# A change to a kernel

A Trainium2 kernel in Tile for eight cores. Each change is traced through the code before it is run; then its result is given, and at the end why.

## The inputs

From the reference program:

~~~python
kernel_name = 'mk_conv_seq_d2_conv_nchw512_f4ee38'
~~~

The reference program's inputs, by name, type and shape, before any split over the cores:

~~~text
x: bfloat16 [8, 512, 32, 32]
L0_conv_gn_weight: bfloat16 [512]
L0_conv_gn_bias: bfloat16 [512]
L0_conv_w_qkv: bfloat16 [1536, 512]
L0_conv_b_qkv: bfloat16 [1536]
L0_conv_w_proj: bfloat16 [512, 512]
L0_conv_b_proj: bfloat16 [512]
L1_conv_gamma: bfloat16 [512]
L1_conv_beta: bfloat16 [512]
L1_conv_q_w: bfloat16 [512, 512]
L1_conv_q_b: bfloat16 [512]
L1_conv_k_w: bfloat16 [512, 512]
L1_conv_k_b: bfloat16 [512]
L1_conv_v_w: bfloat16 [512, 512]
L1_conv_v_b: bfloat16 [512]
L1_conv_p_w: bfloat16 [512, 512]
L1_conv_p_b: bfloat16 [512]
~~~

## The kernel

This version passes the check below.

~~~python
from collections import deque
from contextlib import ExitStack
from concourse import bass, mybir
from concourse.libnrt import PhysicalAddress, logical_to_physical_core_id
from concourse.kernels.custom_comms.operand import get_peer_info
ET = mybir.EngineType
AF = mybir.ActivationFunctionType
OP = mybir.AluOpType
BF = mybir.dt.bfloat16
F32 = mybir.dt.float32
I32 = mybir.dt.int32
T = 1024
C = 512
LIM_LO = 2.0 ** -40
LIM_HI = 2.0 ** 40
def input_shard_spec():
    eight = ("core_a", "core_b", "hbm")
    return {"x": (eight, None, None, None), "L1_conv_k_w": (None, eight), "L1_conv_p_w": (eight, None)}
def make_identity(nc, t):
    nc.gpsimd.memset(t, 1.0)
    nc.gpsimd.affine_select(out=t, in_=t, pattern=[[-1, 128]], compare_op=OP.is_equal, fill=0.0, base=0, channel_multiplier=1)
def make_blocks(nc, t, size, value):
    n = 128 // size
    v = t.rearrange("p (g i) -> p g i", i=size)
    nc.gpsimd.memset(t, value)
    nc.gpsimd.affine_select(out=v, in_=v, pattern=[[-size, n], [0, size]], compare_op=OP.is_ge, fill=0.0, base=0, channel_multiplier=1)
    nc.gpsimd.affine_select(out=v, in_=v, pattern=[[size, n], [0, size]], compare_op=OP.is_ge, fill=0.0, base=size - 1, channel_multiplier=-1)
def kernel(tc, ins, outs):
    nc = tc.nc
    out = outs[0]
    ov = out.rearrange("b (ct p) h w -> p b ct (h w)", p=128)
    x_d = ins["x"].rearrange("b (ct p) h w -> p (b ct) (h w)", p=128)
    CH = 256
    NCH = T // CH
    with ExitStack() as es:
        const = es.enter_context(tc.tile_pool(name="const", bufs=1))
        work = es.enter_context(tc.tile_pool(name="work", bufs=1))
        pp = es.enter_context(tc.tile_pool(name="pp", bufs=2))
        pc = es.enter_context(tc.tile_pool(name="pc", bufs=2))
        small = es.enter_context(tc.tile_pool(name="small", bufs=4))
        psS = es.enter_context(tc.tile_pool(name="psS", bufs=3, space=bass.MemoryType.PSUM))
        psM = es.enter_context(tc.tile_pool(name="psM", bufs=2, space=bass.MemoryType.PSUM))
        es.enter_context(tc.manual_schedule(engines={ET.PE, ET.DVE, ET.Activation}))
        x = work.tile([128, 4, T], BF, name="x")
        for ct in range(4):
            (nc.sync if ct % 2 == 0 else nc.scalar).dma_start(out=x[:, ct], in_=x_d[:, ct])
        bq = ins["L0_conv_b_qkv"].rearrange("(hp h2 three j) -> three hp h2 j", h2=2, three=3, j=64)
        GW, GB, BQ, BP, GAM, BET, QB, VB2, PB, BV = range(10)
        names = {GW: "L0_conv_gn_weight", GB: "L0_conv_gn_bias", BP: "L0_conv_b_proj", GAM: "L1_conv_gamma", BET: "L1_conv_beta",
                 QB: "L1_conv_q_b", VB2: "L1_conv_v_b", PB: "L1_conv_p_b"}
        rows_a = const.tile([12, 128], BF, name="rows_a")
        rows_b = const.tile([28, 128], BF, name="rows_b")
        def load_vec(eng, i):
            dst = rows_a[4 * i:4 * i + 4, :] if i < 3 else rows_b[4 * i - 12:4 * i - 8, :]
            if i in names:
                eng.dma_start(out=dst, in_=ins[names[i]].rearrange("(a b) -> a b", b=128))
            else:
                eng.dma_start(out=dst.rearrange("a (h2 j) -> a h2 j", h2=2), in_=bq[0 if i == BQ else 2])
        for i in (GW, GB, BQ):
            load_vec(nc.sync, i)
        wr = [work.tile([128, 4, C], BF, name=f"wr{k}") for k in range(3)]
        wsrc = ins["L0_conv_w_qkv"].rearrange("(hp h2 three j) c -> three h2 j hp c", h2=2, three=3, j=64)
        for k in range(3):
            for h2 in range(2):
                nc.sync.dma_start(out=wr[k][64 * h2:64 * h2 + 64], in_=wsrc[k, h2])
        wks = work.tile([128, 4, 64], BF, name="wks")
        wps = work.tile([64, C], BF, name="wps")
        def load_w(name):
            t = work.tile([128, 4, C], BF, name="r_" + name)
            nc.sync.dma_start(out=t[:], in_=ins[name].rearrange("(ot p) c -> p ot c", p=128))
            return t
        w_qr = load_w("L1_conv_q_w")
        nc.sync.dma_start(out=wks[:], in_=ins["L1_conv_k_w"].rearrange("(ot p) c -> p ot c", p=128))
        nc.sync.dma_start(out=wps[:], in_=ins["L1_conv_p_w"][:, :])
        w_vr = load_w("L1_conv_v_w")
        w_pr = load_w("L0_conv_w_proj")
        for i in (BET, GAM, QB, VB2, BV, BP, PB):
            load_vec(nc.sync, i)
        warm = const.tile([128, 512], BF, name="warm")
        nc.vector.memset(warm[:], 0.0)
        warmx = const.tile([128, 1], F32, name="warmx")
        nc.scalar.activation(warmx[:], warm[:, 0:1], AF.Exp)
        ident = const.tile([128, 128], BF, name="ident")
        make_identity(nc, ident[:])
        m16 = const.tile([128, 128], F32, name="m16")
        make_blocks(nc, m16[:], 16, 1.0 / 16)
        mhalf = const.tile([128, 4], F32, name="mhalf")
        nc.gpsimd.memset(mhalf[:], -0.5)
        m64 = const.tile([128, 128], F32, name="m64")
        make_blocks(nc, m64[:], 64, 1.0 / 64 / T)
        ones = const.tile([128, 128], BF, name="ones")
        nc.gpsimd.memset(ones[:], 1.0)
        mine = const.tile([128, 640], BF, name="mine")
        nc.gpsimd.memset(mine[:, 512:640], 0.0)
        vt = [work.tile([128, 8, 65], BF, name=f"vt{i}") for i in range(8)]
        for sb in range(8):
            nc.gpsimd.memset(vt[sb][:, :, 64:65], 1.0)
        def spin(n):
            ps = psS.tile([128, 512], F32, tag="S", name="spin")
            for i in range(n):
                nc.tensor.matmul(ps[:], lhsT=warm[:, 0:128], rhs=warm[:], start=True, stop=True)
        spin(15)
        def flip_w(src, dst, ot, act=False):
            ps = psM.tile([128, 4, 128], BF, tag="m", name="tps")
            for ct in range(4):
                nc.tensor.transpose(ps[:, ct], src[:, ot, ct * 128:(ct + 1) * 128], ident[:])
            if act:
                nc.scalar.copy(dst[:, :, ot * 128:(ot + 1) * 128], ps[:])
            else:
                nc.vector.tensor_copy(dst[:, :, ot * 128:(ot + 1) * 128], ps[:])
        def affine(st, w, b):
            g = psM.tile([128, 4, 2], F32, tag="m", name="gps")
            gf = g[:].rearrange("p a b -> p (a b)")
            nc.tensor.matmul(gf, lhsT=m16[:], rhs=st[:].rearrange("p a b -> p (a b)"), start=True, stop=True)
            nc.tensor.transpose(vps[:], rows_a[:], ident[:12, :12])
            var = small.tile([128, 4], F32, name="var")
            gs = small.tile([128, 4, 2], F32, name="gs")
            nc.vector.tensor_copy(gs[:], g[:])
            nc.vector.tensor_tensor(var[:], gs[:, :, 0], gs[:, :, 0], OP.mult)
            nc.vector.tensor_tensor(var[:], gs[:, :, 1], var[:], OP.subtract)
            rs = small.tile([128, 4], F32, name="rs")
            nc.vector.tensor_scalar(var[:], in0=var[:], scalar1=0.0, scalar2=1e-5, op0=OP.max, op1=OP.add)
            nc.gpsimd.tensor_tensor(rs[:], var[:], mhalf[:, 0:4], OP.pow)
            nc.vector.tensor_copy(va[:].rearrange("p a b -> p (a b)"), vps[:])
            a = small.tile([128, 4], F32, name="a_g1")
            d = small.tile([128, 4], F32, name="d_g1")
            mw = small.tile([128, 4], F32, name="mw")
            nc.vector.tensor_tensor(mw[:], gs[:, :, 0], w, OP.mult)
            nc.vector.tensor_tensor(a[:], rs[:], w, OP.mult)
            nc.vector.tensor_tensor(d[:], rs[:], mw[:], OP.mult)
            nc.vector.tensor_tensor(d[:], b, d[:], OP.subtract)
            return a, d
        st1 = const.tile([128, 4, 2], F32, name="st1")
        junk = work.tile([128, T], BF, name="junk")
        va = const.tile([128, 3, 4], F32, name="va")
        vps = psM.tile([128, 12], BF, tag="m", name="vps")
        nc.scalar.activation(junk[:], x[:, 1], AF.Identity, scale=1.0 / T, accum_out=st1[:, 1, 0:1])
        nc.scalar.activation(junk[:], x[:, 1], AF.Square, scale=1.0 / 32, accum_out=st1[:, 1, 1:2])
        half3 = small.tile([128, 2], F32, name="half3")
        nc.scalar.activation(junk[:, 0:512], x[:, 3, 0:512], AF.Identity, scale=1.0 / T, accum_out=half3[:, 0:1])
        nc.scalar.activation(junk[:, 0:512], x[:, 3, 0:512], AF.Square, scale=1.0 / 32, accum_out=half3[:, 1:2])
        bs = {ct: small.tile([128, 2, 6], F32, name=f"bs{ct}") for ct in (0, 2, 3)}
        ag = {ct: small.tile([128, 2], F32, name=f"ag{ct}") for ct in (0, 2, 3)}
        m2 = small.tile([128, 1], F32, name="m2")
        def bn(ct, k):
            nc.vector.bn_stats(bs[ct][:, k], x[:, ct, k * 512:(k + 1) * 512])
        def agg(ct):
            nc.vector.bn_aggr(ag[ct][:], bs[ct][:].rearrange("p a b -> p (a b)"))
        def moments(ct):
            nc.vector.tensor_copy(st1[:, ct, 0:1], ag[ct][:, 0:1])
            nc.vector.scalar_tensor_tensor(st1[:, ct, 1:2], in0=ag[ct][:, 0:1], scalar=ag[ct][:, 0:1], in1=ag[ct][:, 1:2], op0=OP.mult, op1=OP.add)
        bn(0, 0)
        bn(0, 1)
        bn(2, 0)
        agg(0)
        bn(2, 1)
        moments(0)
        nc.vector.bn_stats(bs[3][:, 0], x[:, 3, 512:1024])
        agg(2)
        nc.vector.bn_aggr(ag[3][:], bs[3][:, 0])
        moments(2)
        nc.vector.scalar_tensor_tensor(m2[:], in0=ag[3][:, 0:1], scalar=ag[3][:, 0:1], in1=ag[3][:, 1:2], op0=OP.mult, op1=OP.add)
        nc.vector.scalar_tensor_tensor(st1[:, 3, 0:1], in0=ag[3][:, 0:1], scalar=0.5, in1=half3[:, 0:1], op0=OP.mult, op1=OP.add)
        nc.vector.scalar_tensor_tensor(st1[:, 3, 1:2], in0=m2[:], scalar=0.5, in1=half3[:, 1:2], op0=OP.mult, op1=OP.add)
        wT = [work.tile([128, 4, C], BF, name=f"wT{k}") for k in range(3)]
        a1, d1 = affine(st1, va[:, GW], va[:, GB])
        flip_w(wr[0], wT[0], 0, act=True)
        flip_w(wr[1], wT[1], 0, act=True)
        flip_w(wr[0], wT[0], 1, act=True)
        flip_w(wr[1], wT[1], 1, act=True)
        spin(3)
        h = work.tile([128, 4, T], BF, name="h")
        for ct in range(3):
            nc.vector.tensor_scalar(h[:, ct], in0=x[:, ct], scalar1=a1[:, ct:ct + 1], scalar2=d1[:, ct:ct + 1], op0=OP.mult, op1=OP.add)
        nc.scalar.activation(h[:, 3], x[:, 3], AF.Identity, scale=a1[:, 3:4], bias=d1[:, 3:4])
        q = [work.tile([128, T], BF, name=f"q{i}") for i in range(4)]
        k_ = [work.tile([128, T], BF, name=f"k{i}") for i in range(4)]
        aT = work.tile([128, 8, C], BF, name="aT")
        a_ = work.tile([128, 4, T], BF, name="a_")
        rall = const.tile([128, 72], F32, name="rall")
        rl0 = rall[:, 0:64].rearrange("p (a b) -> p a b", b=4)
        rl1 = rall[:, 64:72].rearrange("p (a b) -> p a b", b=2)
        rls = []
        def qk_half(hp, w, th):
            dst = (q if w == 0 else k_)[hp]
            ps = psM.tile([128, 512], F32, tag="m", name="qps")
            for ct in range(4):
                nc.tensor.matmul(ps[:], lhsT=wT[w][:, ct, hp * 128:(hp + 1) * 128], rhs=h[:, ct, th * 512:(th + 1) * 512], start=ct == 0, stop=ct == 3)
            if w == 1 and hp == 0:
                nc.scalar.copy(dst[:, th * 512:(th + 1) * 512], ps[:])
            elif w == 1:
                nc.vector.tensor_copy(dst[:, th * 512:(th + 1) * 512], ps[:])
            else:
                nc.vector.tensor_scalar(dst[:, th * 512:(th + 1) * 512], in0=ps[:], scalar1=va[:, BQ, hp:hp + 1], scalar2=None, op0=OP.add)
        def v_proj(sb):
            ps = psM.tile([128, 512], F32, tag="m", name="vps2")
            for ct in range(4):
                nc.tensor.matmul(ps[:], lhsT=h[:, ct, sb * 128:(sb + 1) * 128], rhs=wT[2][:, ct], start=ct == 0, stop=ct == 3)
            nc.vector.tensor_copy(vt[sb][:, :, 0:64], ps[:].rearrange("p (a b) -> p a b", b=64))
        def scores(hp, P, sb):
            for th in range(2):
                S = psS.tile([128, 2, 512], F32, tag="S", name="S")
                for e in range(2):
                    nc.tensor.matmul(S[:, e], lhsT=k_[hp][64 * e:64 * e + 64, sb * 128:(sb + 1) * 128],
                                     rhs=q[hp][64 * e:64 * e + 64, th * 512:(th + 1) * 512], start=True, stop=True)
                nc.scalar.activation(P[:, :, sb, th * 512:(th + 1) * 512], S[:], AF.Exp, scale=0.125)
        def attend(hp, P, e, half):
            head = 2 * hp + e
            ps = psM.tile([128, 4, 65], F32, tag="m", name="avps")
            for i in range(4):
                tb = half * 4 + i
                for sb in range(8):
                    nc.tensor.matmul(ps[:, i], lhsT=P[:, e, sb, tb * 128:(tb + 1) * 128], rhs=vt[sb][:, head], start=sb == 0, stop=sb == 7)
            r = rl0[:, 2 * head + half]
            nc.vector.reciprocal(r, ps[:, :, 64])
            nc.vector.tensor_tensor(aT[:, half * 4:half * 4 + 4, head * 64:head * 64 + 64], ps[:, :, 0:64],
                                    r.unsqueeze(2).broadcast_to([128, 4, 64]), OP.mult)
        def flip(hp, half):
            tp = psM.tile([128, 512], BF, tag="m", name="atp")
            for i in range(4):
                nc.tensor.transpose(tp[:, i * 128:(i + 1) * 128], aT[:, half * 4 + i, hp * 128:(hp + 1) * 128], ident[:])
            nc.vector.tensor_copy(a_[:, hp, half * 512:(half + 1) * 512], tp[:])
        wpT = work.tile([128, 4, C], BF, name="wpT")
        every = work.tile([128, 8, 640], BF, name="every")
        M = work.tile([128, 4, C], BF, name="M", tag="wr0")
        brow = const.tile([1, 2, C], BF, name="brow")
        vec = const.tile([128, 7, 4], F32, name="vec")
        vecb = const.tile([128, 7, 4], BF, name="vecb")
        raw = const.tile([128, 2, 4, 64], BF, name="raw")
        wpsT = const.tile([128, 4, 64], BF, name="wpsT")
        def vectors():
            ps = psM.tile([128, 28], BF, tag="m", name="vps2")
            nc.tensor.transpose(ps[:], rows_b[:], ident[:28, :28])
            nc.vector.tensor_copy(vec[:].rearrange("p a b -> p (a b)"), ps[:])
            nc.vector.tensor_copy(vecb[:].rearrange("p a b -> p (a b)"), ps[:])
        def col(i):
            return vec[:, i - 3]
        def colb(i, ct):
            return vecb[:, i - 3, ct:ct + 1]
        def flip_p():
            ps = psM.tile([128, 4, 64], BF, tag="m", name="pps")
            for mt in range(4):
                nc.tensor.transpose(ps[:, mt], wps[:, mt * 128:(mt + 1) * 128], ident[:64, :64])
            nc.vector.tensor_copy(wpsT[:], ps[:])
        def fold(i, l, r):
            ps = psM.tile([128, 4, 64], F32, tag="m", name="fps")
            for cb in range(4):
                for ot in range(4):
                    nc.tensor.matmul(ps[:, cb], lhsT=l[:, ot, cb * 128:(cb + 1) * 128], rhs=r[:, ot], start=ot == 0, stop=ot == 3)
            nc.vector.tensor_copy(raw[:, i], ps[:])
            nc.vector.tensor_tensor(mine[:, 256 * i:256 * i + 256].rearrange("p (a b) -> p a b", b=64), ps[:],
                                    col(GAM).unsqueeze(2).broadcast_to([128, 4, 64]), OP.mult)
        def fold_bias():
            ps = psM.tile([1, 2, 64], F32, tag="m", name="rps")
            for i, (b, w) in enumerate(((QB, wks), (VB2, wpsT))):
                for ct in range(4):
                    nc.tensor.matmul(ps[:, i], lhsT=colb(b, ct), rhs=w[:, ct], start=ct == 0, stop=False)
                for ct in range(4):
                    nc.tensor.matmul(ps[:, i], lhsT=colb(BET, ct), rhs=raw[:, i, ct], start=False, stop=ct == 3)
            nc.vector.tensor_copy(mine[0:1, 512:640], ps[:].rearrange("p a b -> p (a b)"))
        def gather():
            with tc.collective(replica_groups=[list(range(8))], shared_outs=[every[:]], sems=1) as cg:
                cg.remote_dma_broadcast_einops(every[:], mine[:], remote_sem=cg.sems[0], repeat="R p f -> S p R f")
                cg.wait_inc(cg.sems[0], 16, acquire=[every[:]])
        b0 = const.tile([128, 4], F32, name="b0")
        b1 = const.tile([128, 4], F32, name="b1")
        ub = const.tile([128, 4], F32, name="ub")
        def carried():
            ps = psM.tile([128, 4], F32, tag="m", name="bps")
            for ob in range(4):
                for ct in range(4):
                    nc.tensor.matmul(ps[:, ob:ob + 1], lhsT=wpT[:, ct, ob * 128:(ob + 1) * 128], rhs=colb(BV, ct), start=ct == 0, stop=ct == 3)
            nc.vector.tensor_tensor(b0[:], ps[:], col(BP), OP.add)
        def spread():
            nc.gpsimd.tensor_copy(M[:].rearrange("p ct (r i) -> p r ct i", i=64), every[:, :, 0:256].rearrange("p r (ct i) -> p r ct i", i=64))
            nc.gpsimd.tensor_copy(brow[:].rearrange("p b (r i) -> p r b i", i=64), every[0:1, :, 512:640].rearrange("p r (b i) -> p r b i", i=64))
        def gathered_bias():
            ps = psM.tile([128, 2, 4], F32, tag="m", name="gbps")
            for i in range(2):
                for cb in range(4):
                    nc.tensor.matmul(ps[:, i, cb:cb + 1], lhsT=brow[:, i, cb * 128:(cb + 1) * 128], rhs=ones[0:1, 0:1], start=True, stop=True)
            nc.vector.tensor_tensor(ub[:], ps[:, 0], col(GAM), OP.mult)
            nc.vector.tensor_tensor(b1[:], ps[:, 1], col(PB), OP.add)
        for w in range(2):
            for th in range(2):
                qk_half(0, w, th)
        qk = lambda hp: [(1.05, lambda w=w, th=th: qk_half(hp, w, th)) for w in range(2) for th in range(2)]
        av = lambda hp, e, half: (1.1, lambda: attend(hp, P[hp], e, half))
        fl = lambda hp, half: (0.3, lambda: flip(hp, half))
        fw = lambda k, ot: (0.25, lambda: flip_w(wr[k], wT[k], ot))
        fp = lambda ot: (0.25, lambda: flip_w(w_pr, wpT, ot))
        vp = [(1.05, lambda sb=sb: v_proj(sb)) for sb in range(8)]
        P = [None] * 4
        q1, q2, q3 = qk(1), qk(2), qk(3)
        fill = {
            0: [q1[0], fw(2, 0), q1[1], fw(2, 1), q1[2], fw(2, 2), q1[3], fw(2, 3)] + vp,
            1: [av(0, 0, 0), fw(0, 2), av(0, 1, 0), fw(1, 2), av(0, 0, 1), fl(0, 0), av(0, 1, 1), q2[0], fl(0, 1)] + q2[1:],
            2: [av(1, 0, 0), fw(0, 3), av(1, 1, 0), fw(1, 3), av(1, 0, 1), fl(1, 0), av(1, 1, 1), q3[0], fl(1, 1)] + q3[1:],
            3: [(0.1, vectors), av(2, 0, 0), (0.25, flip_p), (0.6, lambda: fold(0, w_qr, wks)), av(2, 1, 0), fp(0), (0.6, lambda: fold(1, w_vr, wpsT)),
                av(2, 0, 1), fl(2, 0), fp(1), av(2, 1, 1), (0.3, fold_bias), (0.0, gather), fp(2), fl(2, 1), fp(3), (0.0, spread), (0.4, carried)],
        }
        for hp in range(4):
            P[hp] = pp.tile([128, 2, 8, T], BF, tag="P", name="P")
            todo, total, done = deque(fill[hp]), sum(c for c, _ in fill[hp]), 0.0
            for sb in range(8):
                scores(hp, P[hp], sb)
                while todo and done + todo[0][0] / 2 <= total * (sb + 1) / 8 + 1e-6:
                    done += todo[0][0]
                    todo.popleft()[1]()
            while todo:
                todo.popleft()[1]()
        x1 = work.tile([128, 4, T], BF, name="x1")
        xb = work.tile([128, 4, T], BF, name="xb", tag="x")
        h2 = work.tile([128, 4, T], BF, name="h2", tag="h")
        u = work.tile([128, 4, T], BF, name="u", tag="aT")
        sAB = const.tile([128, 4, 2, 2], F32, name="sAB")
        pr = {}
        def proj(ob, th, cts):
            if (ob, th) not in pr:
                pr[ob, th] = psS.tile([128, 2, 512], F32, tag="S", name="pps")
                pr[ob + 1, th] = pr[ob, th][:, 1]
                pr[ob, th] = pr[ob, th][:, 0]
            for ct in cts:
                nc.tensor.matmul(pr[ob, th], lhsT=wpT[:, ct, ob * 128:(ob + 1) * 128],
                                 rhs=a_[:, ct, th * 512:(th + 1) * 512], start=ct == 0, stop=ct == 3)
        def finish0(ob, th):
            cols = slice(th * 512, (th + 1) * 512)
            nc.vector.scalar_tensor_tensor(x1[:, ob, cols], in0=pr[ob, th], scalar=b0[:, ob:ob + 1], in1=x[:, ob, cols], op0=OP.add, op1=OP.add, accum_out=sAB[:, ob, th, 0:1])
            nc.scalar.activation(junk[:, cols], x1[:, ob, cols], AF.Square, accum_out=sAB[:, ob, th, 1:2])
        rs2 = {}
        def stats2(o):
            g = psM.tile([128, 2, 2], F32, tag="m", name="gps2")
            for th in range(2):
                nc.tensor.matmul(g[:], lhsT=m64[:], rhs=sAB[:, o:o + 2, th], start=th == 0, stop=th == 1)
            gs = small.tile([128, 2, 2], F32, name="gs2")
            nc.vector.tensor_copy(gs[:], g[:])
            var = small.tile([128, 2], F32, name="var2")
            nc.vector.tensor_tensor(var[:], gs[:, :, 0], gs[:, :, 0], OP.mult)
            nc.vector.tensor_tensor(var[:], gs[:, :, 1], var[:], OP.subtract)
            rs = small.tile([128, 2], F32, name="rs2")
            nc.vector.tensor_scalar(var[:], in0=var[:], scalar1=0.0, scalar2=1e-5, op0=OP.max, op1=OP.add)
            nc.gpsimd.tensor_tensor(rs[:], var[:], mhalf[:, 0:2], OP.pow)
            for i in range(2):
                rs2[o + i] = gs[:, i, 0:1], rs[:, i:i + 1]
        def apply2(ob):
            m, rs = rs2[ob]
            for th in range(2):
                cols = slice(th * 512, (th + 1) * 512)
                nc.vector.tensor_scalar(h2[:, ob, cols], in0=x1[:, ob, cols], scalar1=m, scalar2=rs, op0=OP.subtract, op1=OP.mult)
        attend(3, P[3], 0, 0)
        attend(3, P[3], 1, 0)
        for ob in range(4):
            proj(ob, 0, (0, 1, 2))
        flip(3, 0)
        attend(3, P[3], 0, 1)
        for ob in range(4):
            proj(ob, 0, (3,))
        finish0(0, 0)
        finish0(1, 0)
        attend(3, P[3], 1, 1)
        proj(0, 1, (0, 1, 2))
        finish0(2, 0)
        flip(3, 1)
        finish0(3, 0)
        proj(1, 1, (0, 1, 2))
        proj(0, 1, (3,))
        proj(1, 1, (3,))
        finish0(0, 1)
        finish0(1, 1)
        proj(2, 1, (0, 1, 2))
        proj(3, 1, (0, 1, 2))
        proj(2, 1, (3,))
        proj(3, 1, (3,))
        stats2(0)
        finish0(2, 1)
        finish0(3, 1)
        gathered_bias()
        spin(7)
        apply2(0)
        apply2(1)
        ut = {}
        def u_part(cb, th, cts):
            if (cb, th) not in ut:
                if cb < 3:
                    if (cb, 0) not in ut:
                        both = psS.tile([128, T], F32, tag="S", name="ups")
                        ut[cb, 0], ut[cb, 1] = both[:, 0:512], both[:, 512:1024]
                else:
                    ut[cb, th] = psM.tile([128, 512], F32, tag="m", name="ups2")[:]
            for ct in cts:
                nc.tensor.matmul(ut[cb, th], lhsT=M[:, ct, cb * 128:(cb + 1) * 128], rhs=h2[:, ct, th * 512:(th + 1) * 512], start=ct == 0, stop=ct == 3)
        def u_all(cbs, cts):
            for cb in cbs:
                for th in range(2):
                    u_part(cb, th, cts)
        def u_out(cb, th, eng):
            cols = slice(th * 512, (th + 1) * 512)
            if eng == 0:
                nc.scalar.activation(u[:, cb, cols], ut[cb, th], AF.Identity, bias=ub[:, cb:cb + 1], scale=col(GAM)[:, cb:cb + 1])
            else:
                nc.vector.tensor_scalar(u[:, cb, cols], in0=ut[cb, th], scalar1=col(GAM)[:, cb:cb + 1], scalar2=ub[:, cb:cb + 1], op0=OP.mult, op1=OP.add)
        u_all((0, 1, 2), (0,))
        stats2(2)
        u_all((0, 1, 2), (1,))
        apply2(2)
        u_all((3,), (0, 1))
        apply2(3)
        u_all((0, 1, 2, 3), (2,))
        for cb in (3, 0, 1, 2):
            for th in range(2):
                u_part(cb, th, (3,))
            for th in range(2):
                u_out(cb, th, th)
        vn = [work.tile([128, C], BF, name=f"vn{i}", tag=f"vt{i}") for i in range(8)]
        def vn_proj(sb):
            ps = psM.tile([128, 512], F32, tag="m", name="nps")
            for ct in range(4):
                nc.tensor.matmul(ps[:], lhsT=h2[:, ct, sb * 128:(sb + 1) * 128], rhs=every[:, :, 256 + ct * 64:320 + ct * 64], start=ct == 0, stop=ct == 3)
            if sb % 2:
                nc.vector.tensor_copy(vn[sb][:], ps[:])
            else:
                nc.scalar.copy(vn[sb][:], ps[:])
        scale2 = float(C) ** -0.5
        grp = T // CH
        def scores1(ci, Pc, sg):
            S = psS.tile([128, grp, CH], F32, tag="S", name="S1")
            for i in range(grp):
                sb = sg * grp + i
                for ct in range(4):
                    nc.tensor.matmul(S[:, i], lhsT=h2[:, ct, sb * 128:(sb + 1) * 128], rhs=u[:, ct, ci * CH:(ci + 1) * CH], start=ct == 0, stop=ct == 3)
            nc.scalar.activation(Pc[:, sg * grp:(sg + 1) * grp], S[:], AF.Exp, scale=scale2)
        recv = [pp.tile([128, NCH // 2, 8, 4, CH], BF, tag="P", name="recv") for _ in range(2)]
        flag = const.tile([1, 8], I32, name="flag")
        flags = const.tile([1, 8, 8], I32, name="flags")
        nc.gpsimd.memset(flag[:], 0)
        ccs = ExitStack()
        cc = ccs.enter_context(tc.collective(replica_groups=[list(range(8))], shared_outs=[r[:] for r in recv] + [flags[:]], sems=2 * NCH + 3))
        ys = [work.tile([128, 4, CH], BF, name=f"y{ci}", tag=f"q{ci}") for ci in range(NCH)]
        def send(ci):
            cols = slice(ci * CH, (ci + 1) * CH)
            rv = recv[ci // 2][:, ci % 2]
            y = ys[ci]
            last = ci + 1 == NCH
            groups = [(ob, ob + 1) for ob in range(4)] if last else [(0, 2), (2, 4)]
            s0 = 2 * ci
            for arm in tc.SwitchCoreId([ET.Pool, ET.SP], n=128):
                rank = arm.logical % 8
                PA = lambda l: PhysicalAddress.from_phys(logical_to_physical_core_id(l, arm.node_id_4), node_id=arm.node_id_4)
                dst = PA(arm.logical - rank)
                if rank:
                    p = get_peer_info(arm.pa, dst)
                    for i, (o0, o1) in enumerate(groups):
                        cc.remote_dma(rv[:, rank, o0:o1], y[:, o0:o1], remote_sem=cc.sems[s0 + i], pid=p.peer_pid, routing_id=p.peer_routing_id, dma_engine_mask=p.peer_dma_mask)
                else:
                    if ci == 0:
                        cc.wait_entry_barrier(synchronizes=[])
                    tot = sum(get_peer_info(PA(arm.logical + j), dst).peer_dma_mask.bit_count() for j in range(1, 8))
                    for o0, o1 in groups:
                        nc.sync.dma_start(out=ov[:, 0, o0:o1, cols], in_=y[:, o0:o1])
                    for i, (o0, o1) in enumerate(groups):
                        cc.wait_inc(cc.sems[s0 + i], tot, acquire=[rv[:, :, o0:o1]])
                        for ob in range(o0, o1):
                            nc.sync.dma_start(out=ov[:, 1:8, ob, cols], in_=rv[:, 1:8, ob])
        def rowsum1(Pc):
            lp = psS.tile([128, 2], F32, tag="S", name="lps")
            for i in range(2):
                for sb in range(8):
                    nc.tensor.matmul(lp[:, i:i + 1], lhsT=Pc[:, sb, i * 128:(i + 1) * 128], rhs=ones[:, 0:1], start=sb == 0, stop=sb == 7)
            r = rl1[:, len(rls)]
            rls.append(r)
            nc.vector.reciprocal(r, lp[:])
            dg = small.tile([128, 2, 128], BF, name="dg", bufs=2)
            for i in range(2):
                nc.vector.tensor_scalar(dg[:, i], in0=ident[:], scalar1=r[:, i:i + 1], scalar2=None, op0=OP.mult)
            return dg
        def spread1(dg):
            ps = psS.tile([128, CH], F32, tag="S", name="rbps")
            nc.tensor.matmul(ps[:], lhsT=ones[:], rhs=dg[:].rearrange("p a b -> p (a b)"), start=True, stop=True)
            rl = small.tile([128, CH], F32, name="rl", bufs=2)
            nc.scalar.copy(rl[:], ps[:])
            return rl
        def raise_flag():
            hi = small.tile([128, 1], F32, name="hi")
            nc.vector.tensor_reduce(hi[:], rall[:], axis=mybir.AxisListType.X, op=OP.max)
            lo = small.tile([128, 1], F32, name="lo")
            nc.vector.tensor_reduce(lo[:], rall[:], axis=mybir.AxisListType.X, op=OP.min)
            ok = small.tile([128, 1], F32, name="ok")
            nc.vector.tensor_scalar(ok[:], in0=lo[:], scalar1=LIM_LO, scalar2=None, op0=OP.is_ge)
            nc.vector.scalar_tensor_tensor(ok[:], in0=hi[:], scalar=LIM_HI, in1=ok[:], op0=OP.is_le, op1=OP.mult)
            bad = small.tile([128, 1], BF, name="bad")
            nc.vector.tensor_scalar(bad[:], in0=ok[:], scalar1=-1.0, scalar2=1.0, op0=OP.mult, op1=OP.add)
            return bad
        def send_flag(bad):
            ps = psS.tile([1, 1], F32, tag="S", name="badps")
            nc.tensor.matmul(ps[:], lhsT=bad[:], rhs=ones[:, 0:1], start=True, stop=True)
            nc.vector.tensor_copy(flag[:, 0:1], ps[:])
        def attend1(ci, Pc, rl, ob, mid=None):
            ps = psM.tile([128, CH], F32, tag="m", name="ops")
            for sb in range(8):
                nc.tensor.matmul(ps[:], lhsT=vn[sb][:, ob * 128:(ob + 1) * 128], rhs=Pc[:, sb], start=sb == 0, stop=sb == 7)
            if mid is not None:
                rl = spread1(mid)
            tmp = small.tile([128, CH], BF, name="tmp")
            nc.vector.tensor_tensor(tmp[:], ps[:], rl[:], OP.mult)
            nc.vector.tensor_tensor(ys[ci][:, ob], tmp[:], xb[:, ob, ci * CH:(ci + 1) * CH], OP.add)
            return rl
        Pc = [pc.tile([128, 8, CH], BF, tag="Pc", name="Pc")]
        for sb in range(4):
            vn_proj(sb)
        scores1(0, Pc[0], 0)
        scores1(0, Pc[0], 1)
        vn_proj(4)
        vn_proj(5)
        dg = rowsum1(Pc[0])
        vn_proj(6)
        vn_proj(7)
        rl = spread1(dg)
        for ob in range(4):
            nc.vector.tensor_scalar(xb[:, ob], in0=x1[:, ob], scalar1=b1[:, ob:ob + 1], scalar2=None, op0=OP.add)
        for ci in range(NCH):
            more = ci + 1 < NCH
            if more:
                Pc.append(pc.tile([128, 8, CH], BF, tag="Pc", name="Pc"))
                scores1(ci + 1, Pc[ci + 1], 0)
            rl = attend1(ci, Pc[ci], rl, 0, None if more else dg)
            attend1(ci, Pc[ci], rl, 1)
            if not more:
                send_flag(bad)
            if more and ci + 2 < NCH:
                scores1(ci + 1, Pc[ci + 1], 1)
            attend1(ci, Pc[ci], rl, 2)
            if ci + 2 == NCH:
                scores1(ci + 1, Pc[ci + 1], 1)
            elif more:
                dg = rowsum1(Pc[ci + 1])
            attend1(ci, Pc[ci], rl, 3)
            if ci + 2 == NCH:
                dg = rowsum1(Pc[ci + 1])
            elif more:
                rl = spread1(dg)
            if ci + 2 == NCH:
                bad = raise_flag()
            send(ci)
        cc.remote_dma_broadcast_einops(flags[:], flag[:], remote_sem=cc.sems[2 * NCH + 2], repeat="R p f -> S p R f")
        cc.wait_inc(cc.sems[2 * NCH + 2], 16, acquire=[flags[:]])
        ccs.close()
        anybad = const.tile([1, 1], I32, name="anybad")
        nc.vector.tensor_reduce(anybad[:], flags[:].rearrange("p a b -> p (a b)"), axis=mybir.AxisListType.X, op=OP.max)
        def softmax_rows(S, scale):
            Sf = S[:].rearrange("p a b -> p (a b)")
            nm = small.tile([128, 1], F32, name="nm")
            nc.vector.tensor_reduce(nm[:], Sf, axis=mybir.AxisListType.X, op=OP.max)
            nc.vector.tensor_scalar(nm[:], in0=nm[:], scalar1=-scale, scalar2=None, op0=OP.mult)
            Pn = pc.tile([128, 8, 128], BF, tag="Pc", name="Pn")
            l = small.tile([128, 1], F32, name="lrow")
            nc.scalar.activation(Pn[:].rearrange("p a b -> p (a b)"), Sf, AF.Exp, scale=scale, bias=nm[:], accum_out=l[:])
            nc.vector.reciprocal(l[:], l[:])
            nc.vector.tensor_scalar(Pn[:], in0=Pn[:], scalar1=l[:], scalar2=None, op0=OP.mult)
            tp = psM.tile([128, 8, 128], BF, tag="m", name="ptp")
            for sb in range(8):
                nc.tensor.transpose(tp[:, sb], Pn[:, sb], ident[:])
            PT = pc.tile([128, 8, 128], BF, tag="Pc", name="PT")
            nc.vector.tensor_copy(PT[:], tp[:])
            return PT
        v = nc.values_load(anybad[0:1, 0:1], min_val=0, max_val=128)
        with tc.If(v > 0):
            x = work.tile([128, 4, T], BF, name="x", tag="x")
            h = work.tile([128, 4, T], BF, name="h", tag="h")
            for ct in range(4):
                nc.sync.dma_start(out=x[:, ct], in_=x_d[:, ct])
                nc.vector.tensor_scalar(h[:, ct], in0=x[:, ct], scalar1=a1[:, ct:ct + 1], scalar2=d1[:, ct:ct + 1], op0=OP.mult, op1=OP.add)
            q = [work.tile([128, T], BF, name=f"q{i}", tag=f"q{i}") for i in range(4)]
            k_ = [work.tile([128, T], BF, name=f"k{i}", tag=f"k{i}") for i in range(4)]
            vt = [work.tile([128, 8, 65], BF, name=f"vt{i}", tag=f"vt{i}") for i in range(8)]
            aT = work.tile([128, 8, C], BF, name="aT", tag="aT")
            for hp in range(4):
                for w in range(2):
                    for th in range(2):
                        qk_half(hp, w, th)
            for sb in range(8):
                v_proj(sb)
            for hp in range(4):
                for tb in range(8):
                    for e in range(2):
                        S = psS.tile([128, 2, 512], F32, tag="S", name="Sf")
                        for th in range(2):
                            nc.tensor.matmul(S[:, th], lhsT=q[hp][64 * e:64 * e + 64, tb * 128:(tb + 1) * 128],
                                             rhs=k_[hp][64 * e:64 * e + 64, th * 512:(th + 1) * 512], start=True, stop=True)
                        PT = softmax_rows(S, 0.125)
                        ps = psM.tile([128, 64], F32, tag="m", name="afps")
                        head = 2 * hp + e
                        for sb in range(8):
                            nc.tensor.matmul(ps[:], lhsT=PT[:, sb], rhs=vt[sb][:, head, 0:64], start=sb == 0, stop=sb == 7)
                        nc.vector.tensor_copy(aT[:, tb, head * 64:head * 64 + 64], ps[:])
                for half in range(2):
                    flip(hp, half)
            pr.clear()
            for th in range(2):
                for ob in range(4):
                    proj(ob, th, (0, 1, 2, 3))
                    finish0(ob, th)
            h2 = work.tile([128, 4, T], BF, name="h2", tag="h")
            u = work.tile([128, 4, T], BF, name="u", tag="aT")
            xb = work.tile([128, 4, T], BF, name="xb", tag="x")
            vn = [work.tile([128, C], BF, name=f"vn{i}", tag=f"vt{i}") for i in range(8)]
            for o in (0, 2):
                stats2(o)
                for ob in (o, o + 1):
                    apply2(ob)
                    nc.vector.tensor_scalar(xb[:, ob], in0=x1[:, ob], scalar1=b1[:, ob:ob + 1], scalar2=None, op0=OP.add)
            ut.clear()
            for cb in range(4):
                for th in range(2):
                    u_part(cb, th, (0, 1, 2, 3))
                for th in range(2):
                    u_out(cb, th, th)
            for sb in range(8):
                vn_proj(sb)
            yf = [work.tile([128, 4, 512], BF, name=f"yf{half}", tag=f"wr{1 + half}") for half in range(2)]
            for tb in range(8):
                S = psS.tile([128, 2, 512], F32, tag="S", name="Sf")
                for th in range(2):
                    for ct in range(4):
                        nc.tensor.matmul(S[:, th], lhsT=u[:, ct, tb * 128:(tb + 1) * 128], rhs=h2[:, ct, th * 512:(th + 1) * 512], start=ct == 0, stop=ct == 3)
                PT = softmax_rows(S, scale2)
                for ob in range(4):
                    ps = psM.tile([128, 128], F32, tag="m", name="ofps")
                    for sb in range(8):
                        nc.tensor.matmul(ps[:], lhsT=vn[sb][:, ob * 128:(ob + 1) * 128], rhs=PT[:, sb], start=sb == 0, stop=sb == 7)
                    nc.vector.tensor_tensor(yf[tb // 4][:, ob, tb % 4 * 128:tb % 4 * 128 + 128], ps[:], xb[:, ob, tb * 128:(tb + 1) * 128], OP.add)
            rf = [pp.tile([128, 8, 4, 512], BF, tag="P", name="rf") for _ in range(2)]
            with tc.collective(replica_groups=[list(range(8))], shared_outs=[r[:] for r in rf], sems=2) as cf:
                for half in range(2):
                    cf.remote_dma_broadcast_einops(rf[half][:].rearrange("p r a b -> p r (a b)"), yf[half][:].rearrange("p a b -> p (a b)"),
                                                   remote_sem=cf.sems[half], repeat="R p f -> S p R f")
                for half in range(2):
                    cf.wait_inc(cf.sems[half], 16, acquire=[rf[half][:]])
            for half in range(2):
                for ob in range(4):
                    nc.sync.dma_start(out=ov[:, :, ob, half * 512:(half + 1) * 512], in_=rf[half][:, :, ob])
~~~

## The check

Each version is built for the chip and then run in the instruction-level simulator with its race detector on. The run must end, and the outputs must be finite and agree with the reference within bounds. A version can fail by a data race, a semaphore race, a deadlock, NaN or inf, wrong values, a read of memory that it has not written, or a refusal by the build. The simulator fills memory that was never written with NaN and refuses most reads of bytes that still belong to an earlier tile. Tile gives a tile its slot at its first write; tiles of one tag take their slots in the order in which the code first writes them, while other ready work may be reordered; a deadlock over slots is found when the kernel is built.

## Change 1, to the kernel above

~~~diff
--- before.py
+++ after.py
@@ -15,7 +15,7 @@
 LIM_HI = 2.0 ** 40
 def input_shard_spec():
     eight = ("core_a", "core_b", "hbm")
-    return {"x": (eight, None, None, None), "L1_conv_k_w": (None, eight), "L1_conv_p_w": (eight, None)}
+    return {"x": (eight, None, None, None), "L0_conv_w_proj": (eight, None), "L1_conv_k_w": (None, eight), "L1_conv_p_w": (eight, None)}
 def make_identity(nc, t):
     nc.gpsimd.memset(t, 1.0)
     nc.gpsimd.affine_select(out=t, in_=t, pattern=[[-1, 128]], compare_op=OP.is_equal, fill=0.0, base=0, channel_multiplier=1)
@@ -58,11 +58,19 @@
                 eng.dma_start(out=dst.rearrange("a (h2 j) -> a h2 j", h2=2), in_=bq[0 if i == BQ else 2])
         for i in (GW, GB, BQ):
             load_vec(nc.sync, i)
-        wr = [work.tile([128, 4, C], BF, name=f"wr{k}") for k in range(3)]
+        wr = [work.tile([128, 2, C], BF, name=f"wr{k}") for k in range(2)]
         wsrc = ins["L0_conv_w_qkv"].rearrange("(hp h2 three j) c -> three h2 j hp c", h2=2, three=3, j=64)
-        for k in range(3):
+        for k in range(2):
             for h2 in range(2):
-                nc.sync.dma_start(out=wr[k][64 * h2:64 * h2 + 64], in_=wsrc[k, h2])
+                nc.sync.dma_start(out=wr[k][64 * h2:64 * h2 + 64], in_=wsrc[k, h2, :, 0:2])
+        own = work.tile([128, C], BF, name="own")
+        ownp = work.tile([64, C], BF, name="ownp")
+        pid = nc.sync.partition_id()
+        wown = ins["L0_conv_w_qkv"].rearrange("(h three jo ji) c -> three h jo ji c", three=3, jo=8, ji=8)
+        nc.sync.dma_start(out=own[0:64].rearrange("(jo ji) c -> jo ji c", ji=8), in_=wown[2, bass.ds(pid, 1)].squeeze(0))
+        for k in range(2):
+            nc.sync.dma_start(out=own[64 + 32 * k:96 + 32 * k].rearrange("(h ji) c -> h ji c", ji=8), in_=wown[k, 4:8, bass.ds(pid, 1)].squeeze(1))
+        nc.sync.dma_start(out=ownp[:], in_=ins["L0_conv_w_proj"][:, :])
         wks = work.tile([128, 4, 64], BF, name="wks")
         wps = work.tile([64, C], BF, name="wps")
         def load_w(name):
@@ -73,7 +81,6 @@
         nc.sync.dma_start(out=wks[:], in_=ins["L1_conv_k_w"].rearrange("(ot p) c -> p ot c", p=128))
         nc.sync.dma_start(out=wps[:], in_=ins["L1_conv_p_w"][:, :])
         w_vr = load_w("L1_conv_v_w")
-        w_pr = load_w("L0_conv_w_proj")
         for i in (BET, GAM, QB, VB2, BV, BP, PB):
             load_vec(nc.sync, i)
         warm = const.tile([128, 512], BF, name="warm")
@@ -100,14 +107,33 @@
             for i in range(n):
                 nc.tensor.matmul(ps[:], lhsT=warm[:, 0:128], rhs=warm[:], start=True, stop=True)
         spin(15)
-        def flip_w(src, dst, ot, act=False):
-            ps = psM.tile([128, 4, 128], BF, tag="m", name="tps")
+        mine_a = const.tile([128, 4, 192], BF, name="mine_a")
+        every_a = work.tile([128, 8, 4 * 192], BF, name="every_a")
+        ea = every_a[:].rearrange("p r (ct i) -> p r ct i", i=192)
+        wT = [work.tile([128, 4, C], BF, name=f"wT{k}") for k in range(2)]
+        wpT = work.tile([128, 4, C], BF, name="wpT")
+        def flip_w(k):
+            ps = psS.tile([128, 2, 4, 128], BF, tag="S", name="tps")
+            for ot in range(2):
+                for ct in range(4):
+                    nc.tensor.transpose(ps[:, ot, ct], wr[k][:, ot, ct * 128:(ct + 1) * 128], ident[:])
+            nc.scalar.copy(wT[k][:, :, 0:128], ps[:, 0])
+            nc.scalar.copy(wT[k][:, :, 128:256], ps[:, 1])
+        def flip_own():
+            ps = psS.tile([128, 4, 192], BF, tag="S", name="ops")
             for ct in range(4):
-                nc.tensor.transpose(ps[:, ct], src[:, ot, ct * 128:(ct + 1) * 128], ident[:])
-            if act:
-                nc.scalar.copy(dst[:, :, ot * 128:(ot + 1) * 128], ps[:])
-            else:
-                nc.vector.tensor_copy(dst[:, :, ot * 128:(ot + 1) * 128], ps[:])
+                nc.tensor.transpose(ps[:, ct, 0:128], own[:, ct * 128:(ct + 1) * 128], ident[:])
+                nc.tensor.transpose(ps[:, ct, 128:192], ownp[:, ct * 128:(ct + 1) * 128], ident[:64, :64])
+            nc.vector.tensor_copy(mine_a[:], ps[:])
+        def gather_a():
+            with tc.collective(replica_groups=[list(range(8))], shared_outs=[every_a[:]], sems=1) as cg:
+                cg.remote_dma_broadcast_einops(every_a[:], mine_a[:].rearrange("p a b -> p (a b)"), remote_sem=cg.sems[0], repeat="R p f -> S p R f")
+                cg.wait_inc(cg.sems[0], 16, acquire=[every_a[:]])
+            for k in range(2):
+                for ct in range(4):
+                    nc.gpsimd.tensor_copy(wT[k][:, ct, 256:512].rearrange("p (h r i) -> p h r i", h=4, r=8),
+                                          ea[:, :, ct, 64 + 32 * k:96 + 32 * k].rearrange("p r (h i) -> p h r i", h=4))
+            nc.gpsimd.tensor_copy(wpT[:].rearrange("p ct (r i) -> p ct r i", r=8), ea[:, :, :, 128:192].rearrange("p r ct i -> p ct r i"))
         def affine(st, w, b):
             g = psM.tile([128, 4, 2], F32, tag="m", name="gps")
             gf = g[:].rearrange("p a b -> p (a b)")
@@ -162,13 +188,12 @@
         nc.vector.scalar_tensor_tensor(m2[:], in0=ag[3][:, 0:1], scalar=ag[3][:, 0:1], in1=ag[3][:, 1:2], op0=OP.mult, op1=OP.add)
         nc.vector.scalar_tensor_tensor(st1[:, 3, 0:1], in0=ag[3][:, 0:1], scalar=0.5, in1=half3[:, 0:1], op0=OP.mult, op1=OP.add)
         nc.vector.scalar_tensor_tensor(st1[:, 3, 1:2], in0=m2[:], scalar=0.5, in1=half3[:, 1:2], op0=OP.mult, op1=OP.add)
-        wT = [work.tile([128, 4, C], BF, name=f"wT{k}") for k in range(3)]
+        flip_w(0)
+        flip_w(1)
+        flip_own()
+        gather_a()
+        spin(3)
         a1, d1 = affine(st1, va[:, GW], va[:, GB])
-        flip_w(wr[0], wT[0], 0, act=True)
-        flip_w(wr[1], wT[1], 0, act=True)
-        flip_w(wr[0], wT[0], 1, act=True)
-        flip_w(wr[1], wT[1], 1, act=True)
-        spin(3)
         h = work.tile([128, 4, T], BF, name="h")
         for ct in range(3):
             nc.vector.tensor_scalar(h[:, ct], in0=x[:, ct], scalar1=a1[:, ct:ct + 1], scalar2=d1[:, ct:ct + 1], op0=OP.mult, op1=OP.add)
@@ -195,7 +220,7 @@
         def v_proj(sb):
             ps = psM.tile([128, 512], F32, tag="m", name="vps2")
             for ct in range(4):
-                nc.tensor.matmul(ps[:], lhsT=h[:, ct, sb * 128:(sb + 1) * 128], rhs=wT[2][:, ct], start=ct == 0, stop=ct == 3)
+                nc.tensor.matmul(ps[:], lhsT=h[:, ct, sb * 128:(sb + 1) * 128], rhs=ea[:, :, ct, 0:64], start=ct == 0, stop=ct == 3)
             nc.vector.tensor_copy(vt[sb][:, :, 0:64], ps[:].rearrange("p (a b) -> p a b", b=64))
         def scores(hp, P, sb):
             for th in range(2):
@@ -220,9 +245,8 @@
             for i in range(4):
                 nc.tensor.transpose(tp[:, i * 128:(i + 1) * 128], aT[:, half * 4 + i, hp * 128:(hp + 1) * 128], ident[:])
             nc.vector.tensor_copy(a_[:, hp, half * 512:(half + 1) * 512], tp[:])
-        wpT = work.tile([128, 4, C], BF, name="wpT")
         every = work.tile([128, 8, 640], BF, name="every")
-        M = work.tile([128, 4, C], BF, name="M", tag="wr0")
+        M = [work.tile([128, 2, C], BF, name=f"M{i}", tag=f"wr{i}") for i in range(2)]
         brow = const.tile([1, 2, C], BF, name="brow")
         vec = const.tile([128, 7, 4], F32, name="vec")
         vecb = const.tile([128, 7, 4], BF, name="vecb")
@@ -272,7 +296,8 @@
                     nc.tensor.matmul(ps[:, ob:ob + 1], lhsT=wpT[:, ct, ob * 128:(ob + 1) * 128], rhs=colb(BV, ct), start=ct == 0, stop=ct == 3)
             nc.vector.tensor_tensor(b0[:], ps[:], col(BP), OP.add)
         def spread():
-            nc.gpsimd.tensor_copy(M[:].rearrange("p ct (r i) -> p r ct i", i=64), every[:, :, 0:256].rearrange("p r (ct i) -> p r ct i", i=64))
+            for i in range(2):
+                nc.gpsimd.tensor_copy(M[i][:].rearrange("p ct (r i) -> p r ct i", i=64), every[:, :, 128 * i:128 * i + 128].rearrange("p r (ct i) -> p r ct i", i=64))
             nc.gpsimd.tensor_copy(brow[:].rearrange("p b (r i) -> p r b i", i=64), every[0:1, :, 512:640].rearrange("p r (b i) -> p r b i", i=64))
         def gathered_bias():
             ps = psM.tile([128, 2, 4], F32, tag="m", name="gbps")
@@ -284,31 +309,28 @@
         for w in range(2):
             for th in range(2):
                 qk_half(0, w, th)
-        qk = lambda hp: [(1.05, lambda w=w, th=th: qk_half(hp, w, th)) for w in range(2) for th in range(2)]
-        av = lambda hp, e, half: (1.1, lambda: attend(hp, P[hp], e, half))
-        fl = lambda hp, half: (0.3, lambda: flip(hp, half))
-        fw = lambda k, ot: (0.25, lambda: flip_w(wr[k], wT[k], ot))
-        fp = lambda ot: (0.25, lambda: flip_w(w_pr, wpT, ot))
-        vp = [(1.05, lambda sb=sb: v_proj(sb)) for sb in range(8)]
-        P = [None] * 4
-        q1, q2, q3 = qk(1), qk(2), qk(3)
-        fill = {
-            0: [q1[0], fw(2, 0), q1[1], fw(2, 1), q1[2], fw(2, 2), q1[3], fw(2, 3)] + vp,
-            1: [av(0, 0, 0), fw(0, 2), av(0, 1, 0), fw(1, 2), av(0, 0, 1), fl(0, 0), av(0, 1, 1), q2[0], fl(0, 1)] + q2[1:],
-            2: [av(1, 0, 0), fw(0, 3), av(1, 1, 0), fw(1, 3), av(1, 0, 1), fl(1, 0), av(1, 1, 1), q3[0], fl(1, 1)] + q3[1:],
-            3: [(0.1, vectors), av(2, 0, 0), (0.25, flip_p), (0.6, lambda: fold(0, w_qr, wks)), av(2, 1, 0), fp(0), (0.6, lambda: fold(1, w_vr, wpsT)),
-                av(2, 0, 1), fl(2, 0), fp(1), av(2, 1, 1), (0.3, fold_bias), (0.0, gather), fp(2), fl(2, 1), fp(3), (0.0, spread), (0.4, carried)],
-        }
-        for hp in range(4):
+        def run(hp):
             P[hp] = pp.tile([128, 2, 8, T], BF, tag="P", name="P")
-            todo, total, done = deque(fill[hp]), sum(c for c, _ in fill[hp]), 0.0
             for sb in range(8):
                 scores(hp, P[hp], sb)
-                while todo and done + todo[0][0] / 2 <= total * (sb + 1) / 8 + 1e-6:
-                    done += todo[0][0]
-                    todo.popleft()[1]()
-            while todo:
-                todo.popleft()[1]()
+                for f, *a in fill[hp][sb]:
+                    f(*a)
+        P = [None] * 4
+        def av(hp, e, half):
+            attend(hp, P[hp], e, half)
+        def steps(hp):
+            return [[(qk_half, hp, 1, 1)], [(av, hp - 1, 0, 0)], [(av, hp - 1, 1, 0)], [(flip, hp - 1, 0), (qk_half, hp + 1, 0, 0)],
+                    [(av, hp - 1, 0, 1)], [(av, hp - 1, 1, 1)], [(flip, hp - 1, 1), (qk_half, hp + 1, 0, 1)], [(qk_half, hp + 1, 1, 0)]]
+        fill = [
+            [[(qk_half, 1, 0, 0)], [(qk_half, 1, 0, 1)], [(qk_half, 1, 1, 0), (v_proj, 0)], [(v_proj, 1)],
+             [(v_proj, 2), (v_proj, 3)], [(v_proj, 4)], [(v_proj, 5), (v_proj, 6)], [(v_proj, 7)]],
+            steps(1),
+            steps(2),
+            [[(qk_half, 3, 1, 1)], [(vectors,), (av, 2, 0, 0)], [(av, 2, 1, 0)], [(flip, 2, 0), (flip_p,), (fold, 0, w_qr, wks)],
+             [(av, 2, 0, 1)], [(fold, 1, w_vr, wpsT), (fold_bias,), (gather,), (spread,)], [(av, 2, 1, 1)], [(flip, 2, 1), (carried,)]],
+        ]
+        for hp in range(4):
+            run(hp)
         x1 = work.tile([128, 4, T], BF, name="x1")
         xb = work.tile([128, 4, T], BF, name="xb", tag="x")
         h2 = work.tile([128, 4, T], BF, name="h2", tag="h")
@@ -388,7 +410,7 @@
                 else:
                     ut[cb, th] = psM.tile([128, 512], F32, tag="m", name="ups2")[:]
             for ct in cts:
-                nc.tensor.matmul(ut[cb, th], lhsT=M[:, ct, cb * 128:(cb + 1) * 128], rhs=h2[:, ct, th * 512:(th + 1) * 512], start=ct == 0, stop=ct == 3)
+                nc.tensor.matmul(ut[cb, th], lhsT=M[ct // 2][:, ct % 2, cb * 128:(cb + 1) * 128], rhs=h2[:, ct, th * 512:(th + 1) * 512], start=ct == 0, stop=ct == 3)
         def u_all(cbs, cts):
             for cb in cbs:
                 for th in range(2):
@@ -616,7 +638,7 @@
                     u_out(cb, th, th)
             for sb in range(8):
                 vn_proj(sb)
-            yf = [work.tile([128, 4, 512], BF, name=f"yf{half}", tag=f"wr{1 + half}") for half in range(2)]
+            yf = [work.tile([128, 4, 512], BF, name=f"yf{half}", tag=("r_L1_conv_q_w", "r_L1_conv_v_w")[half]) for half in range(2)]
             for tb in range(8):
                 S = psS.tile([128, 2, 512], F32, tag="S", name="Sf")
                 for th in range(2):
~~~

### Trace

1. The hunks in order:
- `L0_conv_w_proj` becomes sharded over eight.
- `wr` shrinks to two `[128, 2, C]` tiles. `own`, `ownp` and `pid` are new, with five DMAs that fill `own` and `ownp`.
- The load of `w_pr` goes.
- `mine_a`, `every_a`, view `ea`, `wT` (two tiles), `wpT`, `flip_w(k)`, `flip_own` and `gather_a` are defined. PSUM tag "S" replaces "m" for the flips.
- The flips and the gather move ahead of `affine`.
- `v_proj` reads `ea` instead of `wT[2]`.
- `M` becomes two tiles under tags `wr0`, `wr1`; `spread` and `u_part` follow.
- `fill` becomes explicit lists.
- Fallback `yf` moves to tags `r_L1_conv_q_w` and `r_L1_conv_v_w`.

2. Are the rows in `own` the right ones? `wown` is three, h, jo, ji, c with sizes 3, 8, 8, 8, 512. `wown[2, ds(pid,1)].squeeze(0)` is [8,8,512]: all 64 V rows of head pid, into partitions 0..63. `wown[k, 4:8, ds(pid,1)].squeeze(1)` is [4,8,512]: heads 4..7, jo = pid, into 64..95 (k=0) and 96..127 (k=1). All 128 partitions are written.

3. Is the dynamic index in range? The axes it indexes have 8 entries, and eight cores give 0..7 if `partition_id` counts them. The printed lines do not define that call. The gather needs pid to equal its R order; nothing printed contradicts it.

4. Do the SBUF destinations break the partition rule? `own[0:64].rearrange("(jo ji) c -> jo ji c")` has dims [8 rows, 8], [1 row, 8], [1, 512]. The Trainium skill's page on DMA says an SBUF-side pattern whose non-leading dim steps whole partitions mis-addresses on silicon, because later steps stay inside the partition. Here the two partition dims are adjacent and contiguous, so they equal one dim of 64 (and 32 for `(h ji)`), unlike the transposed form given there. Whether they are merged on the destination side is not printed. This remains a real risk, of a refusal or wrong bytes, but not a demonstrated one.

5. Transposes. `flip_own` writes `ps[:, ct, 0:128]` from `own` [128,128] and `ps[:, ct, 128:192]` from `ownp` [64,128] with `ident[:64, :64]`; output is [128,64]. The tile is 4·192·2 = 1536 B, in one bank. Pieces start at ct·384 B and ct·384+256 B, all 4-byte aligned with even lengths, which the PSUM page requires of 2-byte transposes. `flip_w` uses 2·4·128·2 = 2048 B, exactly one bank. These 2-byte transposes overwrite rather than accumulate, all read operands that start at partition 0 and share their bank only with each other, so sharing it is harmless here. `flip_w` reads `wr[k]` with ot 0 and 1, loaded from `wsrc[k, h2, :, 0:2]` = [64,2,512]. Columns 0..255 of `wT` come from it.

6. Who writes columns 256..511? `gather_a`: `wT[k][:, ct, 256:512]` as (h 4, r 8, i 8) from `ea[:, :, ct, 64+32k:96+32k]` as r, (h 4, i 8). Column 256 + 64h + 8r + i is head 4+h, j = 8r+i. For k=1, r=7, h=3, i=7: column 511, source 96+31=127 of rank 7, matching partition 127 of `own`. First use is `qk_half(2, ...)` in run 1, after these writes in the code. Patterns are [128,4,8,8], the same rank as the old `M` copy, SBUF to SBUF, so GpSimd may run them.

7. `wpT`: output column 64r+i from `ea[:, r, ct, 128+i]`, row i of core r's shard of 64 rows. That agrees with the new `input_shard_spec`. No other line reads the whole `L0_conv_w_proj`; `w_pr` and `fp` are gone, and `carried` and `proj` use `wpT`.

8. `v_proj`: rhs `ea[:, :, ct, 0:64]` has 8·64 = 512 columns, column 64·head + j, as `wT[2]` had. The bias path is unchanged.

9. Collective. `mine_a` is written once by `nc.vector.tensor_copy(mine_a[:], ps[:])`, all 768 elements; `every_a` rows are [8,768]. The wait is `wait_inc(cg.sems[0], 16, acquire=[every_a[:]])`, and readers of `ea` follow it. Could the later `gather` collide with it? It has its own context, tile and semaphore request, and neither `mine_a` nor `every_a` is rewritten, so an early or late peer overwrites nothing in use. Reuse of a semaphore after the first context closes would rest on the collective's ready exchange, which sequential contexts cannot do without.

10. Could the Pool queue deadlock? The gather needs `mine_a`, from DVE, placed before `affine` on DVE. DVE's later `tensor_tensor(a[:], rs[:], ...)` needs Pool's pow, which may sit behind the gather; the gather needs nothing from after it. PE has `flip_own` before the matmul of `affine`. No cycle, across cores either.

11. PSUM slots. "S" order is spin, flip_w, flip_w, flip_own, spin; three slots. The fourth tile waits on the first spin's matmuls, the fifth on ACT's copies of `flip_w(0)`, earlier in code. "m" holds g, then `vps`; both are drained in `affine`. Closed.

12. Schedule by hand. Run 0 issues `qk_half(1,0,0)`, `(1,0,1)`, `(1,1,0)` and all eight `v_proj`. Run 1: scores at sb=0 read `k_[1]` columns 0..127, available; `qk_half(1,1,1)` follows at sb 0, before sb=4 needs columns 512 up. In `steps(1)` attends (0,0,0), (0,1,0) precede flip(0,0); (0,0,1), (0,1,1) precede flip(0,1). `qk_half(2, ...)` supplies three halves; `steps(2)` begins with the fourth. Run 3 begins with `qk_half(3,1,1)`. P has two slots: P[2] needs the attends of 0, finished in run 1; P[3] needs those of 1, finished in run 2.

13. Run 3 order: `vectors` at sb 1, `flip_p` before `fold(0)`, then `fold(1)`, `fold_bias`, `gather`, `spread`. `col(GAM)`, `wpsT` and `raw` are ready each time. All four attends of hp 2 appear; flip(2,1) follows the last. Tail attends of hp 3 are unchanged.

14. `M[i]` takes ct 2i, 2i+1 from `every[:, :, 128i:128i+128]`; `u_part` uses `M[ct // 2][:, ct % 2]`. Slots `wr0`, `wr1` are 2048 B and their last readers are `flip_w`. Fallback `yf` is 4096 B like `w_qr`, `w_vr`, whose readers end in `fold`; `M` stays live through fallback `u_part`.

15. SBUF growth: wr −8192, third wT −4096, w_pr −4096, own and ownp +2048, mine_a +1536, every_a +12288; net −512 B. Space closes.

16. Every dataflow step closes. The riskiest new access is the load of `own` through a split partition dim with a register index; it is closed only by the adjacency of the split dims, `(jo ji)` and `(h ji)`. The second is reading `ea`, closed by the `acquire` of `every_a`. The forecast is a pass, with the remaining doubt on a refusal or misplacement of that load.

Verdict before the run: it passes the check (chance of passing: 72 in 100).

### Result

The version read memory that it had not written, or went out of bounds.

~~~text
concourse.bass_interp.WorkerFailure: Worker process crashed during simulation: 1 (exit code 1), 2 (exit code 1), 3 (exit code 1), 4 (exit code 1), 5 (exit code 1), 6 (exit code 1), 7 (exit code 1), 8 (exit code 1)
Worker 1 raised ValueError: own_133: access pattern [[4096, 8], [1, 4096]] at element offset 0, with 2-byte elements, spans bytes [0, 8192) of each partition, counted from the tensor's first byte there, but the tensor's bytes there are [0, 1024). On trn2 a run past the end does not wrap into the next partition: it lands on whatever is allocated after the tensor in the same one. Keep the access inside the tensor, or allocate one tensor that covers the whole range
(The other workers' errors are in this exception's `raised`, and on stderr.)
~~~

## Trying a fix

Step 4 named this load. `[[4096, 8], [1, 4096]]` is `own[0:64]` split into `(jo ji)`: the later steps fuse into 8192 bytes per partition against the tensor's 1024. The `(h ji)` loads repeat the slip. Each destination must keep its partitions in one leading dim.

~~~diff
--- before.py
+++ after.py
@@ -68,7 +68,9 @@
         pid = nc.sync.partition_id()
         wown = ins["L0_conv_w_qkv"].rearrange("(h three jo ji) c -> three h jo ji c", three=3, jo=8, ji=8)
-        nc.sync.dma_start(out=own[0:64].rearrange("(jo ji) c -> jo ji c", ji=8), in_=wown[2, bass.ds(pid, 1)].squeeze(0))
+        wv = ins["L0_conv_w_qkv"].rearrange("(h three j) c -> three h j c", three=3, j=64)
+        nc.sync.dma_start(out=own[0:64], in_=wv[2, bass.ds(pid, 1)].squeeze(0))
         for k in range(2):
-            nc.sync.dma_start(out=own[64 + 32 * k:96 + 32 * k].rearrange("(h ji) c -> h ji c", ji=8), in_=wown[k, 4:8, bass.ds(pid, 1)].squeeze(1))
+            for i in range(4):
+                nc.sync.dma_start(out=own[64 + 32 * k + 8 * i:72 + 32 * k + 8 * i], in_=wown[k, 4 + i, bass.ds(pid, 1)].squeeze(0))
         nc.sync.dma_start(out=ownp[:], in_=ins["L0_conv_w_proj"][:, :])
         wks = work.tile([128, 4, 64], BF, name="wks")
~~~

The V load becomes 64 rows of 512 elements on both sides, and eight loads of 8 rows fill partitions 64 to 127, so every destination run is 1024 bytes and all 128 partitions are written once. The row order that `gather_a` and `v_proj` expect is kept, and no SBUF is added. Remaining doubt lies in the indexed source views, and in the gather and the new run order, which the crash may have hidden. Chance of passing: 80 in 100.

The patched version passed the check.

The run confirms that the loads into `own` were at fault and that in the simulator nothing behind them fails; the patched version was not run on a chip. The patch cures the fault and adds no order. It keeps the change whole and gives up only the count of transfers: the two `(h ji)` loads become eight of 8 rows each. Whether those two would have failed by themselves was not run.

## Why change 1 failed

The rule is that of the Trainium skill's page on DMA: the partition of an SBUF operand comes from dim 0 alone, and a run past the row does not wrap. The message states the second half. The kernel before the change split no partition axis on the SBUF side of a DMA; `wr[k][64 * h2:64 * h2 + 64]` keeps it whole in dim 0.

The fault is real on a chip: that page measured such overruns on trn2 as landing in the neighbouring allocation, and most of the intended partitions would not be loaded.

The trace in hindsight. Step 4 stood on the right line and cited the right warning, and kept the risk open. Its argument for the access was the slip: the two partition dims "are adjacent and contiguous, so they equal one dim of 64". In flat indexing `ji` and `c` are contiguous too, so adjacency cannot settle which dims join. The view leaves `ji` outside dim 0, and the page's warning is about non-leading dims that step whole partitions, which `ji` does. Multiplying `ji` by the row length would have shown the overrun before the run.

Step 1 miscounts: the change fills `own` and `ownp` with four DMAs, not five, which has no part in the failure. Step 2's "All 128 partitions are written" checked logical shapes only and is false for the view as lowered. Step 16 then leaned on the same adjacency and forecast a pass. Step 9 asserts an exchange between sequential collectives that the printed lines do not show; the patched version passed with both gathers in place. Step 3's doubt, whether `pid` follows the R order, is settled for the simulator by the same pass.

To carry over. When a DMA's SBUF side is rearranged so that its partition axis is split, write out step and count per dim: if any dim after the first steps whole rows, those steps stay in the partition that dim 0 gives and overrun its row, even where the split blocks are contiguous. The page exempts a destination walked through a DGE shape register.
